# A change to a kernel

A Trainium2 kernel in raw Bass. Each change is traced through the code before it is run; then its result is given, and at the end why.

## The inputs

The reference program's inputs, by name, type and shape:

~~~text
L0_attn_x: float32 [4, 1024, 512]
L0_attn_Wq_down: float32 [512, 192]
L0_attn_q_norm_w: float32 [192]
L0_attn_Wq_up: float32 [192, 2048]
L0_attn_Wq_pe: float32 [192, 1024]
L0_attn_Wkv_down: float32 [512, 128]
L0_attn_kv_norm_w: float32 [128]
L0_attn_Wkv_up: float32 [128, 2048]
L0_attn_Wk_pe: float32 [512, 64]
L0_attn_k_pe_norm_w: float32 [64]
L0_attn_Wo: float32 [2048, 512]
L0_ffn_weight: float32 [512, 512]
L0_ffn_rram_variation: float32 [512, 512]
~~~

## The kernel

This version passes the check below. Parts that the changes do not touch are left out, as marked.

~~~python
from contextlib import ExitStack
import numpy as np
import concourse.bass as bass
from concourse import mybir
F32 = mybir.dt.float32
F32R = mybir.dt.float32r
BF16 = mybir.dt.bfloat16
ALU = mybir.AluOpType
ACT = mybir.ActivationFunctionType
AX_X = mybir.AxisListType.X
NB = 4
NT = 8
NG = 4
# ... lines 14 to 20 stand in the diff
class Line:
    def __init__(self, ctx, nc, name):
        self.sem = ctx.enter_context(nc.semaphore(name))
        self.value = 0
class Task:
    def __init__(self, engine, waits, issue, line, step, after, busy, lag, key):
        self.engine, self.issue, self.line, self.step = engine, issue, line, step
        self.waits = [w for w in waits if w is not None]
        self.after = [w for w in after if w is not None]
        self.busy, self.lag, self.key = busy, lag, key
        self.token = None
class Queues:
    ENGINES = ("tensor", "vector", "scalar", "gpsimd", "sync")
    HOP = {"tensor": 197, "vector": 130, "scalar": 150, "gpsimd": 165, "sync": 100}
    TO_TENSOR = 60
    def __init__(self):
        self.tasks = []
        self.key = 0
    def put(self, engine, waits, issue, line=None, step=1, after=(), busy=100, lag=0, key=None):
        t = Task(engine, waits, issue, line, step, after, busy, lag,
                 (self.key if key is None else key, len(self.tasks)))
        self.tasks.append(t)
        return t
    def order(self):
        left, users = {}, {}
        for t in self.tasks:
            needs = set(t.waits) | set(t.after)
            left[t] = len(needs)
            for w in needs:
                users.setdefault(w, []).append(t)
        open_ = {e: [t for t in self.tasks if t.engine == e and not left[t]] for e in self.ENGINES}
        free = {e: 0.0 for e in self.ENGINES}
        when = {t: 0.0 for t in self.tasks}
        out = {e: [] for e in self.ENGINES}
        for _ in self.tasks:
            at, e = min((max(free[e], min(when[t] for t in open_[e])), e) for e in self.ENGINES if open_[e])
            t = min((t for t in open_[e] if when[t] <= at), key=lambda t: t.key)
            open_[e].remove(t)
            free[e] = at + t.busy
            out[e].append(t)
            if t.line is not None:
                t.line.value += t.step
                t.token = (t.line.sem, t.line.value)
            for u in users.get(t, ()):
                same = t.engine == u.engine and t not in u.waits
                when[u] = max(when[u], free[e] + (0 if same else t.lag + self.HOP[e] + (self.TO_TENSOR if u.engine == "tensor" else 0)))
# ... lines 67 to 70 left out
    def play(self, tasks, eng):
        met = {}
        for t in tasks:
            for w in t.waits:
                sem, value = w.token
                if met.get(id(sem), 0) < value:
                    eng.wait_ge(sem, value)
# ... lines 78 to 81 left out
            if t.line is not None:
                last.then_inc(t.line.sem, t.step)
# ... lines 84 to 101 left out
def dve(n):
    return 69 + 1.04 * n
def dve2(n):
    return 130 + 0.52 * n
def act(n, extra=0):
    return 52 + 0.832 * n + extra
def mm(*cols):
    return sum(n / 2.4 for n in cols)
class Memory:
    def __init__(self, ctx, nc):
# ... lines 112 to 127 left out
        self.rope = own("rope", [128, NT, 2, 64])
        self.WB = own("WB", [128, 2, WBLOB], F32R)
        self.H = own("H", [128, 4, NT * 128], F32R)
        self.L = own("L", [128, 4, NT * 128], F32R)
        self.V = own("V", [128, NT, 256], F32R)
# ... lines 133 to 136 left out
        self.R1 = own("R1", [128, 2, 4, 64])
        self.R2 = own("R2", [128, 2, 4, 64])
        self.QS = own("QS", [128, 2, 4, 2, 64], F32R)
# ... lines 140 to 145 left out
        ctx.enter_context(nc.sbuf_tensor("map", [128, (at - start) // 4], F32))
        self.banks = [ctx.enter_context(nc.psum_tensor(f"bank{i}", [128, 1024], F32)) for i in range(4)]
    def over(self, name, base, at, shape, dt=F32):
        return self.nc.alloc_sbuf_tensor_at(name, shape, dt, offset=self.place[base] + 4 * at)
def token_parts(t, H, L, V, h_v, v_v):
    c = slice(t % NT * 128, (t % NT + 1) * 128)
    out = []
    for a in range(2):
        out.append((H[:, a:4:2, c].bitcast(F32), h_v[t, :, 0:2, a, :]))
        out.append((L[:, a:4:2, c].bitcast(F32), h_v[t, :, 2:4, a, :]))
    out.append((V[:, t % NT, :].bitcast(F32), v_v[t, :, 1024:1280]))
    return out
def prepare(nc, ctx, q, A, sh, hscr, oscr, wscr):
    def sb(name, shape, dt=F32):
        return ctx.enter_context(nc.sbuf_tensor(name, shape, dt))
    def line(name):
        return Line(ctx, nc, "p_" + name)
    put = q.put
    over = sh.over
    wdh = over("wdh", "P", 0, [128, 4, 384], F32R)
    wdl = over("wdl", "P", 1536, [128, 4, 384], F32R)
    wfh = over("wfh", "P", 3072, [128, 4, 512], F32R)
    wfl = over("wfl", "P", 5120, [128, 4, 512], F32R)
    tmp = over("tmp", "P", 7168, [128, 768], F32R)
    pa = over("pa", "P", 7936, [128, 256])
    XH = over("XH", "QH", 0, [128, 2, 512], F32R)
    XL = over("XL", "QH", 1024, [128, 2, 512], F32R)
    XQ = over("XQ", "QL", 0, [128, 2, 512], F32R)
    XN = over("XN", "QL", 1024, [128, 2, 512])
    X = over("X", "QP", 0, [128, 8, 512])
    XG = over("XG", "PH", 0, [128, 2, 512], BF16)
    kv = over("kv", "PH", 512, [128, 2, 256])
    pbw = over("pbw", "PL", 0, [128, 256])
    KR = over("KR", "PL", 256, [128, 3, 3, 64])
    junk = over("junk", "PL", 832, [128, 192])
    CR = over("CR", "ACC", 0, [128, 8, 384])
    OP = over("OP", "ACC", 3072, [128, 2, 512])
    HT = over("HT", "YH", 0, [128, 3, 1280], F32R)
    fw = over("fw", "H", 0, [128, 4, 512])
    fr = over("fr", "H", 2048, [128, 4, 512])
# ... lines 186 to 191 stand in the diff
    tq = over("tq", "L", 3072, [128, 1024])
    ident, rope, H, L, V, WB = sh.ident, sh.rope, sh.H, sh.L, sh.V, sh.WB
    maskf = sb("maskf", [128, 128])
    nw = sb("nw", [128, 384])
    eps = sb("eps", [128, 2])
# ... lines 197 to 202 stand in the diff
    pX, pD, (pF, pC), pW = ([b[:, 0:512], b[:, 512:1024]] for b in sh.banks)
    l_sq = line("sq")
    ld_i = line("ld_i")
    ld_c = line("ld_c")
    ld_f = line("ld_f")
    ld_d = line("ld_d")
    ld_w = line("ld_w")
    ld_wo = line("ld_wo")
    st_w = [line("st_w0"), line("st_w1")]
    ld_x = [line(f"ld_x{i}") for i in range(8)]
    st_h = [line(f"st_h{i}") for i in range(3)]
    st_o = [line(f"st_o{i}") for i in range(2)]
    l_eps, l_nw, l_wdh, l_wdl, l_fw0, l_fw1, l_fw2, l_fw = (line(n) for n in (
        "eps", "nw", "wdh", "wdl", "fw0", "fw1", "fw2", "fw"))
    l_st, l_xn, l_xt, l_xh, l_xl, l_xq = (line(n) for n in ("st", "xn", "xt", "xh", "xl", "xq"))
    l_d, l_f, l_cr, l_o, l_ss, l_cn, l_kp, l_ct, l_hh, l_hl, l_vv = (
        line(n) for n in ("d", "f", "cr", "o", "ss", "cn", "kp", "ct", "hh", "hl", "vv"))
    l_k = line("k")
    l_wt, l_we, l_wc, l_wm, l_wh, l_wl = (line(n) for n in ("wt", "we", "wc", "wm", "wh", "wl"))
    x_tok = {}
    def dma(waits, dst, src, ln, after=()):
        return put("sync", waits, lambda e: e.dma_start(dst, src), ln, 16, after=after,
                   busy=60 + dst.size() / 90, lag=2000)
    def load_x(t, waits):
        x_tok[t] = dma(waits, X[:, t % 8, :], A["x"][t // NT, (t % NT) * 128:(t % NT + 1) * 128, :],
                       ld_x[t % 8])
    q.key = -10
    id_ld = put("scalar", [], lambda e: e.dma_start(ident[:, :], A["ident"]), ld_i, 16, busy=60, lag=2500)
    for t in range(4):
        load_x(t, [])
    d_ld = None
    for lo, n, w in ((0, 192, "Wq_down"), (192, 128, "Wkv_down"), (320, 64, "Wk_pe")):
        d_ld = dma([], wd[:, :, lo:lo + n], A[w].rearrange("(c p) n -> p c n", p=128), ld_d, [d_ld])
    c_ld = None
    for dst, src in (
# ... lines 238 to 240 left out
        (rope[:, :, :, :], A["rope"].rearrange("(n p) a d -> p n a d", p=128)),
        (maskf[:, :], A["mask"]),
    ):
        c_ld = put("scalar", [], lambda e, d=dst, s=src: e.dma_start(d, s), ld_c, 16, after=[c_ld], busy=60,
                   lag=9000)
    f_ld = None
    for dst, w in ((fw, "weight"), (fr, "rram")):
        f_ld = dma([], dst[:, :, :], A[w].rearrange("(c p) n -> p c n", p=128), ld_f, [f_ld])
    for t in range(4, 8):
        load_x(t, [])
    put("gpsimd", [], lambda e: e.memset(eps[:, 0:1], LN_EPS), l_eps)
    for dst, src in ((sh.identb, ident), (sh.identr, ident), (sh.maskb, maskf)):
        consts = put("gpsimd", [id_ld, c_ld], lambda e, d=dst, s=src: e.tensor_copy(d[:, :], s[:, :]), l_k, busy=500)
    eps_t = put("gpsimd", [], lambda e: e.memset(eps[:, 1:2], RMS_EPS), l_eps)
    put("scalar", [eps_t], lambda e: e.activation(junk[:, 0:1], eps[:, 0:1], ACT.Sqrt), l_sq, busy=1500, key=-20)
    nwq = put("vector", [c_ld], lambda e: e.tensor_scalar(nw[:, 0:192], nw[:, 0:192], SCALE, None, ALU.mult),
              l_nw)
    wd_hi = put("scalar", [d_ld], lambda e: e.activation(wdh[:, :, :], wd[:, :, :], ACT.Copy), l_wdh,
                busy=act(1536))
    wd_lo = put("vector", [wd_hi], lambda e: e.tensor_tensor(wdl[:, :, :], wd[:, :, :], wdh[:, :, :],
                                                             ALU.subtract), l_wdl, busy=dve(1536))
    q.key = 0.5
    ternary = []
    for c in range(4):
        g = ternary[c - 2] if c >= 2 else None
        a = put("vector", [f_ld, g], lambda e, c=c: e.tensor_scalar(
            FT[:, c % 2, :], fw[:, c, :], -0.2, -0.6, ALU.is_lt, ALU.mult), l_fw, busy=dve2(512))
        b = put("vector", [f_ld], lambda e, c=c: e.tensor_scalar(
            fw[:, c, :], fw[:, c, :], 0.2, 0.6, ALU.is_gt, ALU.mult), l_fw, busy=dve2(512), after=[a])
        b = put("vector", [a, b], lambda e, c=c: e.tensor_tensor(
            fw[:, c, :], fw[:, c, :], FT[:, c % 2, :], ALU.add), l_fw, busy=dve(512))
        ternary.append(put("vector", [b], lambda e, c=c: e.tensor_tensor(
            fr[:, c, :], fr[:, c, :], fw[:, c, :], ALU.add), l_fw, busy=dve(512)))
    w_free = [None, None]
    w_turn = 0
    for c in range(4):
        bank = pW[w_turn % 2]
        def tr(e, c=c, bank=bank):
            for o in range(4):
                m = e.transpose(bank[:, o * 128:(o + 1) * 128], fr[:, o, c * 128:(c + 1) * 128], ident[:, :])
            return m
        t = put("tensor", ternary + [id_ld, w_free[w_turn % 2]], tr, l_fw1, busy=440)
        h = put("scalar", [t], lambda e, c=c, bank=bank: e.activation(
            wfh[:, c, :], bank[:, :], ACT.Copy, scale=-0.5), l_fw2, busy=act(512))
        f_done = w_free[w_turn % 2] = put("vector", [h], lambda e, c=c, bank=bank: e.scalar_tensor_tensor(
            out=wfl[:, c, :], in0=bank[:, :], scalar=-0.5, in1=wfh[:, c, :], op0=ALU.mult,
            op1=ALU.subtract), l_fw, busy=dve(560))
        w_turn += 1
    T = NB * NT
# ... lines 290 to 301 stand in the diff
        a = put("vector", [y], lambda e: e.tensor_tensor(s[:, 3, :], s[:, 2, :], s[:, 2, :], ALU.mult), l_st,
                busy=busy)
        a = put("vector", [a, v], lambda e: e.tensor_tensor(s[:, 3, :], s[:, 3, :], s[:, 1, :], ALU.mult), l_st,
                busy=busy)
        a = put("vector", [a], lambda e: e.tensor_scalar(s[:, 3, :], s[:, 3, :], -0.5, 1.5, ALU.mult, ALU.add),
                l_st, busy=busy)
        return put("vector", [a], lambda e: e.tensor_tensor(s[:, 4, :], s[:, 2, :], s[:, 3, :], ALU.mult), l_st,
                   busy=busy)
    def stats(quad):
        m = quad % 2
        for k in range(4):
            t = 4 * quad + k
            a = put("vector", [x_tok[t], bn.get(t - 4)], lambda e, t=t, k=k: e.bn_stats(
                ST[:, k, :], X[:, t % 8, :]), l_st, busy=600)
# ... lines 316 to 327 stand in the diff
            for c in range(4):
                m = e.transpose(bank[:, c * 128:(c + 1) * 128], XN[:, t % 2, c * 128:(c + 1) * 128], ident[:, :])
            return m
        xt[t] = put("tensor", [xn[t], id_ld, xq.get(t - 2), xl.get(t - 2)], tr, l_xt, busy=440)
        xh[t] = put("scalar", [xt[t], dmm.get(t - 2)], lambda e: e.activation(
            XH[:, t % 2, :], bank[:, :], ACT.Copy), l_xh, busy=act(512))
        g = put("vector", [xh[t]], lambda e: e.tensor_scalar(
            XG[:, t % 2, :], bank[:, :], 0.33, None, ALU.is_gt), l_xq, busy=dve(512))
        xq[t] = put("vector", [g, xh[t], fmm.get(t - 2)], lambda e: e.scalar_tensor_tensor(
            out=XQ[:, t % 2, :], in0=bank[:, :], scalar=-0.33, in1=XG[:, t % 2, :], op0=ALU.is_lt,
            op1=ALU.subtract), l_xq, busy=dve(512))
        xl[t] = put("vector", [xh[t], dmm.get(t - 2)], lambda e: e.tensor_tensor(
            XL[:, t % 2, :], bank[:, :], XH[:, t % 2, :], ALU.subtract), l_xl, busy=dve(512))
    def project(t):
# ... lines 342 to 344 left out
                xhc, xlc = XH[:, t % 2, c * 128:(c + 1) * 128], XL[:, t % 2, c * 128:(c + 1) * 128]
                e.matmul(bd[:, 0:384], xhc, wdh[:, c, :], start=(c == 0), stop=False)
                e.matmul(bd[:, 0:384], xhc, wdl[:, c, :], start=False, stop=False)
                m = e.matmul(bd[:, 0:384], xlc, wdh[:, c, :], start=False, stop=(c == 3))
            return m
        def ffn(e):
            for c in range(4):
                xc = XQ[:, t % 2, c * 128:(c + 1) * 128]
                e.matmul(pF[:, :], xc, wfh[:, c, :], start=(c == 0), stop=False)
                m = e.matmul(pF[:, :], xc, wfl[:, c, :], start=False, stop=(c == 3))
            return m
        dmm[t] = put("tensor", [xl[t], wd_lo, cr.get(t - 2)], down, l_d, busy=mm(*[384] * 12))
# ... lines 357 to 384 stand in the diff
            (C[:, sl, 128:256], 192, 320, r[1], [vv.get(t - 3)]),
            (KR[:, sl, 0, :], 320, 384, r[2], [kp.get(t - 3)]),
        ):
            a = put("vector", free + more, lambda e, dst=dst, lo=lo, hi=hi, rr=rr: e.scalar_tensor_tensor(
# ... lines 389 to 397 stand in the diff
            (KR[:, sl, 2, 32:64], KR[:, sl, 0, 0:32], rope[:, i, 1, 32:64]),
        ):
            p = put("gpsimd", [a, c_ld, kp.get(t - 3)], lambda e, dst=dst, s0=s0, s1=s1: e.tensor_tensor(
                dst, s0, s1, ALU.mult), l_kp, busy=250, after=[p])
        b = p
        for o in (384, 448):
# ... lines 404 to 420 stand in the diff
            HT[:, sl, 512:1024], pC[:, :], HT[:, sl, 0:512], ALU.subtract), l_hl, busy=dve(512))
# ... lines 422 to 428 stand in the diff
        ldd = wst["ld"]
        for dst, src, w in ((kv[:, :, :], kv_v[:, :, c2], "t"), (ua[:, :], A["Wq_up"][0:128, c4], "t"),
                            (ub[0:64, :], A["Wq_up"][128:192, c4], "t"),
                            (ub[64:128, :], A["Wq_up"][128:192, c4], "t"),
                            (pa[:, :], A["Wq_pe"][0:128, c2], "q"), (pbw[0:64, :], A["Wq_pe"][128:192, c2], "q"),
                            (pbw[64:128, :], A["Wq_pe"][128:192, c2], "q")):
            ldd = dma(wst[w], dst, src, ld_w, [ldd])
        wst["ld"] = ldd
        wo_ld = dma([wst["w"]], wo[:, :, :], wo_v[:, 4 * g:4 * g + 4, :], ld_wo)
        store = stores.get(g + 2)
        blob = WB[:, g % 2, :]
        def bank():
            k = wst["turn"] % 2
            wst["turn"] += 1
            return pW[k], w_free[k], k
        def tr(srcs):
            pk, free, k = bank()
            def go(e):
                for j, src in enumerate(srcs):
                    m = e.transpose(pk[:, j * 128:(j + 1) * 128], src, ident[:, :])
                return m
            wst["p"] = put("tensor", [ldd, id_ld, free], go, l_wt, busy=440, after=[wst["p"]])
            return pk, wst["p"], k
        pk, t0, k = tr([ua[:, h * 128:(h + 1) * 128] for h in range(4)])
        e0 = w_free[k] = put("scalar", [t0, wst["m"]], lambda e, pk=pk: e.activation(
            tq[:, 0:512], pk[:, :], ACT.Copy), l_we, busy=act(512))
        pk, t1, k = tr([ub[:, h * 128:(h + 1) * 128] for h in range(4)])
        e1 = w_free[k] = put("scalar", [t1, wst["m"]], lambda e, pk=pk: e.activation(
            tq[:, 512:1024], pk[:, :], ACT.Copy), l_we, busy=act(512))
        pk, t2, k = tr([kv[:, a, h * 128:(h + 1) * 128] for a in range(2) for h in range(2)])
        e2 = w_free[k] = put("scalar", [t2, wst["m"], wst["w"]], lambda e, pk=pk: e.activation(
            tk[:, :], pk[:, :], ACT.Copy), l_we, busy=act(512))
        wst["t"] = [t2]
        def products(off):
            pk, free, k = bank()
            def go(e):
                for h in range(4):
                    m = e.matmul(pk[:, h * 128:(h + 1) * 128], tq[:, off + h * 128:off + (h + 1) * 128],
                                 tk[:, (h // 2) * 128:(h // 2 + 1) * 128], start=True, stop=True)
                return m
            wst["p"] = put("tensor", [e0, e1, e2, free], go, l_wm, busy=880, after=[wst["p"]])
            return pk, wst["p"], k
        def two_parts(pk, tok, k, hi, lo):
            a = put("scalar", [tok, store], lambda e: e.activation(hi, pk[:, :], ACT.Copy), l_wh,
                    busy=act(512))
# ... lines 474 to 479 stand in the diff
            b = put("scalar", [tok, free], lambda e: e.activation(
                tmp[64:128, off:off + n], src[64:128, :], ACT.Copy), l_wh, busy=act(n))
            c = put("vector", [a, b, store], lambda e: e.tensor_tensor(
                blob[64:128, at:at + n], src[64:128, :], tmp[64:128, off:off + n], ALU.subtract), l_wl,
                busy=dve(n))
            return [a, b, c]
        done = []
        pk, t3, k = products(0)
        done += two_parts(pk, t3, k, blob[:, WMA:WMA + 512], blob[:, WMA + 512:WMA + 1024])
        pk, t4, k = products(512)
        x = stacked(pk, 512, WMB, 0, t4, wst.get("tmp"))
        w_free[k] = x[-1]
        done += x
        wst["m"] = t4
        a = put("scalar", [ldd, store], lambda e: e.activation(blob[:, WQA:WQA + 256], pa[:, :], ACT.Copy), l_wh,
                busy=act(256))
        b = put("vector", [a, store], lambda e: e.tensor_tensor(
            blob[:, WQA + 256:WQA + 512], pa[:, :], blob[:, WQA:WQA + 256], ALU.subtract), l_wl, busy=dve(256))
        x = stacked(pbw, 256, WQB, 512, ldd, wst.get("tmp"))
        done += [a, b] + x
        wst["tmp"] = x[-1]
        wst["q"] = [b, x[-1]]
        for h in range(4):
            pk, free, k = bank()
            w = put("tensor", [e2, wo_ld, free], lambda e, h=h, pk=pk: e.matmul(
# ... lines 505 to 511 stand in the diff
        wst["end"] = done + [w, wst["t"][0]]
    for quad in range(T // 4 + 1):
        if quad < T // 4:
            q.key = 4 * quad
            stats(quad)
            for t in range(4 * quad, 4 * quad + 4):
                q.key = t
                norm(t)
                turn(t)
                project(t)
# ... lines 522 to 556 stand in the diff
    ACC, P, PH, PL, YH, YL = sh.ACC, sh.P, sh.PH, sh.PL, sh.YH, sh.YL
# ... lines 558 to 563 stand in the diff
        "ld_q", "ld_k", "ld_v", "ld_o", "st"))
    l_s, l_mx, l_ex, l_rc, l_sc, l_t, l_ph, l_pl, l_pv, l_yh, l_yl, l_c, l_acc = (line(n) for n in (
        "s", "mx", "ex", "rc", "sc", "t", "ph", "pl", "pv", "yh", "yl", "c", "acc"))
    l_m, l_qh, l_ql, l_r, l_rp, l_qs, l_qq, l_qp = (line(n) for n in (
        "m", "qh", "ql", "r", "rp", "qs", "qq", "qp"))
    N = NB * NG * NT
    def where(n):
        return n // (NG * NT), n // NT % NG, n % NT
    wo = {}
    wb, lq, lk, lv, lo_, st_tok = {}, {}, {}, {}, {}, {}
    ex_tok, sc_tok, slots, slot_last, p_free = {}, {}, {}, {}, {}
    t_tok, pts, pt_lo, pt_pv = {}, {}, {}, {}
    y_lo, c_tok, acc_tok, a_last = {}, {}, {}, {}
    qdone, qpart, q_used, rope_done, qs_tok, tr_last = {}, {}, {}, {}, {}, {}
    state = {"m": None, "S": 0, "P": 0, "pt": 0, "pe_m": None}
    s_free = [None, None]
    def dma(waits, dst, src, ln, after=()):
        return put("sync", waits, lambda e: e.dma_start(dst, src), ln, 16, after=after,
                   busy=60 + dst.size() / 90, lag=2000)
    def load_w(gi, waits):
        wb[gi] = dma(waits + [prep["w"][gi % NG]], WB[:, gi % 2, 0:WO].bitcast(F32), wscr[gi % NG, :, 0:WO], ld_w[gi % 2])
    def load_wo(gi, waits):
        wo[gi] = dma(waits + [prep["w"][gi % NG]], WB[:, gi % 2, WO:].bitcast(F32), wscr[gi % NG, :, WO:], ld_wo[gi % 2])
    h_v = hscr.rearrange("t p (z a n) -> t p z a n", a=2, n=128)
    def load_h(t, waits, a, lines):
        parts = token_parts(t, H, L, V, h_v, hscr)
        waits = waits + [prep["h"][t]]
        first = dma(waits, *parts[2 * a], lines[t % NT])
        return dma(waits, *parts[2 * a + 1], lines[t % NT], [first])
    def load_q(t, waits):
        lq[t] = load_h(t, waits, 0, ld_q)
    def load_k(t, waits):
        lk[t] = load_h(t, waits, 1, ld_k)
    def load_v(t, waits):
        lv[t] = dma(waits + [prep["h"][t]], *token_parts(t, H, L, V, h_v, hscr)[4], ld_v[t % NT])
    def load_o(t, waits):
        lo_[t] = dma(waits + [prep["o"][t]], ACC[:, t % NT, :], oscr[t, :, :], ld_o[t % NT])
    def score(n, h):
# ... lines 602 to 608 left out
        S = pS[slot]
# ... lines 610 to 615 left out
        tok = None
        for lo, hi in cuts:
# ... lines 618 to 628 left out
            waits = [lk[b * NT + t] for t in range(wide // 128)] + [s_free[slot]]
            waits += list(qdone[n // 2][h // 2]) + [qpart[n // 2][i % 2]]
            tok = put("tensor", waits, mul, l_s, busy=mm(*[hi - lo] * 5, 128 if diag else 0), after=[tok, a_last.get(n)])
        a_last[n] = tok
        before = slot_last.get(ps)
# ... lines 634 to 645 left out
    def turn(n, j):
# ... lines 647 to 650 left out
        def tr(e):
# ... lines 652 to 655 left out
        t = put("tensor", [sc_tok[(n, h)] for h in range(4)] + [pt_lo.get(k - 2)], tr, l_t, busy=428,
                after=[t_tok.get(k - 1)])
# ... lines 658 to 660 left out
        hi = put("scalar", [t, pt_pv.get(k - 2)], lambda e: e.activation(
# ... lines 662 to 664 left out
    def weigh(n, j):
# ... lines 666 to 673 left out
        pt_pv[k] = put("tensor", [pt_lo[k], lv[b * NT + j]] + y_free, mul, l_pv, busy=640,
                       after=[pt_pv.get(k - 1)])
        if j == i:
            hi = put("scalar", [pt_pv[k], c_tok.get(n - 2)], lambda e: e.activation(
# ... lines 678 to 680 left out
    def combine(n):
# ... lines 682 to 684 left out
        tok = None
        for h in range(4):
# ... lines 687 to 693 left out
            tok = put("tensor", [y_lo[n], state["m"], wo[n // NT]], mul, l_c, busy=640,
                      after=[tok, state["pe_m"]])
# ... lines 696 to 705 left out
    def up(pr, half):
# ... lines 707 to 710 left out
        tok = None
        for k in range(2):
            def mul(e, k=k):
# ... lines 714 to 718 left out
                e.matmul(o, mh, H[:, QA, c], start=True, stop=False)
                e.matmul(o, mh, L[:, QA, c], start=False, stop=False)
                e.matmul(o, ml, H[:, QA, c], start=False, stop=False)
                e.matmul(o, mb, H[:, QB, c], start=False, stop=False)
                return e.matmul(o, mb, L[:, QB, c], start=False, stop=True)
            tok = put("tensor", [wb[pr // 4], lq[t], lq[t + 1], state["m"]], mul, l_m, busy=545,
                      after=[tok, state["pe_m"]])
        state["pe_m"] = tok
        src = pM[:, :].rearrange("p (h n) -> p h n", h=2)
        b2, h2 = pr % 2, slice(2 * half, 2 * half + 2)
        free = a_last.get(2 * pr - 3)
        hi = put("scalar", [tok, free], lambda e: e.activation(QH[:, b2, h2, :], src, ACT.Copy), l_qh,
                 busy=act(512))
        lo = put("vector", [hi, free], lambda e: e.tensor_tensor(
            QL[:, b2, h2, :], src, QH[:, b2, h2, :], ALU.subtract), l_ql, busy=dve(512))
        state["m"] = lo
        qdone.setdefault(pr, {})[half] = (hi, lo)
        q_used[pr] = tok
    def up_pe(pr):
        b, g, i = where(2 * pr)
        W = WB[:, (pr // 4) % 2, :]
        t = b * NT + i
        tok = None
        for k in range(2):
            def mul(e, k=k):
                c = slice((i + k) * 128, (i + k + 1) * 128)
                o = pM[:, k * 256:(k + 1) * 256]
                wh, wl, ws = W[:, WQA:WQA + 256], W[:, WQA + 256:WQA + 512], W[:, WQB:WQB + 256]
                e.matmul(o, H[:, QA, c], wh, start=True, stop=False)
                e.matmul(o, H[:, QA, c], wl, start=False, stop=False)
                e.matmul(o, L[:, QA, c], wh, start=False, stop=False)
                e.matmul(o, H[:, QB, c], ws, start=False, stop=False)
                return e.matmul(o, L[:, QB, c], ws, start=False, stop=True)
            tok = put("tensor", [wb[pr // 4], lq[t], lq[t + 1], state["m"]], mul, l_m, busy=545,
                      after=[tok, state["pe_m"]])
        state["pe_m"] = tok
# ... lines 755 to 774 stand in the diff
                m = e.transpose(pM[:, h * 128:(h + 1) * 128].bitcast(F32R),
                                QS[:, k, h, :, :].rearrange("p a d -> p (a d)"), identr[:, :])
# ... lines 777 to 783 stand in the diff
        qpart.setdefault(pr, {})[k] = ev
    late = prep["late"]
    q.key = BASE - 7
    for t in range(NT):
        lq[t] = lk[t] = lv[t] = None
        load_o(t, late)
    for gi in range(2):
        wb[gi] = wo[gi] = None
    for n in range(-3, N + 1):
        b, g, i = where(n)
        q.key = BASE + n + 0.1
        if n % 2 and 0 <= n + 3 < N:
            up_pe((n + 3) // 2)
        if 0 <= n - 1 < N:
            q.key = BASE + n + 0.2
            combine(n - 1)
        if n % 2 and 0 <= n + 3 < N:
            q.key = BASE + n + 0.3
            up((n + 3) // 2, 0)
            q.key = BASE + n + 0.6
            up((n + 3) // 2, 1)
        if n % 2 == 0 and 0 <= n + 2 < N:
            q.key = BASE + n + 0.3
            turn_pe((n + 2) // 2, 0)
            turn_pe((n + 2) // 2, 1)
        if 0 <= n + 1 < N:
            for h in range(4):
                q.key = BASE + n + 0.05 + 0.2 * h
                score(n + 1, h)
        if 0 <= n < N:
            for j in range(i + 1):
                q.key = BASE + n + 0.9 * j / (i + 1)
                turn(n, j)
                q.key = BASE + n + 0.9 * (j + 1) / (i + 1) - 0.5
                weigh(n, j)
            q.key = BASE + n + 0.9
# ... lines 820 to 833 left out
    q.key = 1e6
# ... lines 835 to 838 left out
def build(nc, A, out):
    hscr = nc.dram_tensor("hscr", [NB * NT, 128, 1280], F32).ap()
    oscr = nc.dram_tensor("oscr", [NB * NT, 128, 512], F32).ap()
    wscr = nc.dram_tensor("wscr", [NG, 128, WBLOB], F32).ap()
    with ExitStack() as ctx:
        sh = Memory(ctx, nc)
        q = Queues()
        prep = prepare(nc, ctx, q, A, sh, hscr, oscr, wscr)
# ... lines 847 to 852 left out
def constants():
# ... lines 854 to 856 left out
    rope = np.stack([np.concatenate([cos, cos], 1), np.concatenate([-sin, sin], 1)], 1).astype(np.float32)
# ... lines 858 to 875 left out
~~~

## The check

Each version is built for the chip and then run in the instruction-level simulator with its race detector on. The run must end, and the outputs must be finite and agree with the reference within bounds. A version can fail by a data race, a semaphore race, a deadlock, NaN or inf, wrong values, a read of memory that it has not written, or a refusal by the build. The simulator fills memory that was never written with NaN and refuses most reads of bytes that still belong to an earlier tile. The race detector takes semaphore waits and drains, with what follows from them, as order. Queue order serves between TensorE's matmuls and transposes, except in the row-tile case below; on another engine it does not order a compute instruction's write after an earlier compute instruction's read, whatever the distance. It also counts as data races, when nothing orders them, two engines on one PSUM bank and 32-partition quadrant, reads included; two matmuls from different row tiles of one tiling mode into one bank and quadrant; and two Pool instructions in which different Q7 cores both read or both write the same 16 partitions, the cores being counted from each operand's start partition. A wait on an engine's compute instruction covers its earlier compute instructions. Most reads of SBUF or PSUM bytes last written under another tensor's name are refused, padding included.

## Change 1, to the kernel above

~~~diff
--- before.py
+++ after.py
@@ -14,7 +14,9 @@
 QA, KA, QB, KB = range(4)
 WMA, WMB, WQA, WQB, WO = 0, 1024, 1536, 2048, 2304
 WBLOB = 6400
-BASE = 100
+BASE = 38
+NLAST = 4
+POOLH = ()
 SCALE = float(192) ** -0.5
 LN_EPS = 1e-5
 RMS_EPS = 1e-6
@@ -186,6 +188,7 @@
     FT = over("FT", "V", 0, [128, 2, 512])
     wo = over("wo", "V", 0, [128, 4, 512])
     wd = over("wd", "L", 0, [128, 4, 384])
+    WC = over("WC", "L", 0, [128, 2, 512])
     ua = over("ua", "L", 1536, [128, 512])
     ub = over("ub", "L", 2048, [128, 512])
     tk = over("tk", "L", 2560, [128, 512])
@@ -197,6 +200,7 @@
     ST = sb("ST", [128, 4, 6])
     MV = sb("MV", [128, 2, 4, 2])
     SM = sb("SM", [128, 2, 5, 4])
+    NM = sb("NM", [128, 2, 4])
     SS = sb("SS", [128, 2, 12])
     RM = sb("RM", [128, 2, 5, 12])
     C = sb("C", [128, 3, 512])
@@ -290,12 +294,19 @@
     rstd, xn, xq, xt, xh, xl, dmm, fmm, cr, od = ({} for _ in range(10))
     cn, kp, ct, hh, hl, vv, rms, ostore, hstore, sqd = ({} for _ in range(10))
     normed = {}
-    bn, oe = {}, {}
+    bn, oe, cb = {}, {}, {}
+    l_od, l_wlp = line("od"), line("wlp")
+    l_kbs, l_vhs, l_vvd = line("kbs"), line("vhs"), line("vvd")
     l_oe = line("oe")
-    ld_h = line("ld_h")
-    def newton(s, var, eps_c, add, busy, first, free, n):
+    ld_h, ld_l = line("ld_h"), line("ld_l")
+    h_v = hscr.rearrange("t p (z a n) -> t p z a n", a=2, n=128)
+    def tile_parts(t):
+        return token_parts(t, H, L, V, h_v, hscr)
+    roots = []
+    def newton(s, var, eps_c, add, busy, first, free):
         r = put("scalar", [first, eps_t, free], lambda e: e.activation(
             s[:, 0, :], var, ACT.Sqrt, bias=eps_c), l_sq, busy=200)
+        roots.append(r)
         v = put("vector", [first, free], lambda e: e.tensor_scalar(s[:, 1, :], var, add, None, ALU.add), l_st,
                 busy=busy)
         y = put("vector", [r], lambda e: e.reciprocal(s[:, 2, :], s[:, 0, :]), l_st, busy=busy)
@@ -316,12 +327,15 @@
             bn[t] = put("vector", [a, xn.get(t - 8)], lambda e, k=k: e.bn_aggr(MV[:, m, k, :], ST[:, k, :]),
                         l_st, busy=80)
         rstd[quad] = newton(SM[:, m, :, :], MV[:, m, :, 1], eps[:, 0:1], LN_EPS, 75, bn[4 * quad + 3],
-                            xn.get(4 * quad - 5), 4)
+                            xn.get(4 * quad - 5))
+        rstd[quad] = put("vector", [rstd[quad]], lambda e: e.scalar_tensor_tensor(
+            out=NM[:, m, :], in0=MV[:, m, :, 0], scalar=-1.0, in1=SM[:, m, 4, :], op0=ALU.mult, op1=ALU.mult),
+            l_st, busy=75)
     def norm(t):
         m, k = (t // 4) % 2, t % 4
-        xn[t] = put("vector", [rstd[t // 4], xt.get(t - 2)], lambda e: e.tensor_scalar(
-            XN[:, t % 2, :], X[:, t % 8, :], MV[:, m, k, 0:1], SM[:, m, 4, k:k + 1], ALU.subtract, ALU.mult),
-            l_xn, busy=dve2(512), after=[xn.get(t - 1)])
+        xn[t] = put("scalar", [rstd[t // 4], xt.get(t - 2)], lambda e: e.activation(
+            XN[:, t % 2, :], X[:, t % 8, :], ACT.Identity, bias=NM[:, m, k:k + 1], scale=SM[:, m, 4, k:k + 1]),
+            l_xn, busy=act(512, 235), after=[xn.get(t - 1)])
     def turn(t):
         bank = pX[t % 2]
         def tr(e):
@@ -357,28 +371,35 @@
         fmm[t] = put("tensor", [xq[t], f_done, oe.get(t - 1)], ffn, l_f, busy=mm(*[512] * 8))
         cr[t] = put("scalar", [dmm[t], normed.get(t - 8)], lambda e: e.activation(
             CR[:, t % 8, :], bd[:, 0:384], ACT.Copy), l_cr, busy=act(384))
-        oe[t] = put("scalar", [fmm[t], ostore.get(t - 2)], lambda e: e.activation(
+        if t >= T - NLAST:
+            oe[t] = od[t] = put("vector", [fmm[t], bn[t], xn[t]], lambda e: e.tensor_tensor(
+                X[:, t % 8, :], pF[:, :], X[:, t % 8, :], ALU.add), l_od, busy=dve(512))
+            ostore[t] = dma([od[t]], oscr[t, :, :], X[:, t % 8, :], st_o[t % 2])
+            return
+        oe[t] = put("scalar", [fmm[t], od.get(t - 2)], lambda e: e.activation(
             OP[:, t % 2, :], pF[:, :], ACT.Copy), l_oe, busy=act(512))
-        od[t] = put("gpsimd", [oe[t]], lambda e: e.tensor_tensor(
-            OP[:, t % 2, :], OP[:, t % 2, :], X[:, t % 8, :], ALU.add), l_o, busy=1225)
-        ostore[t] = dma([od[t]], oscr[t, :, :], OP[:, t % 2, :], st_o[t % 2])
+        od[t] = put("gpsimd", [oe[t], bn[t], xn[t]], lambda e: e.tensor_tensor(
+            X[:, t % 8, :], OP[:, t % 2, :], X[:, t % 8, :], ALU.add), l_o, busy=1225)
+        ostore[t] = dma([od[t]], oscr[t, :, :], X[:, t % 8, :], st_o[t % 2])
         if t + 8 < T:
-            load_x(t + 8, [od[t], bn[t], xn[t]])
+            load_x(t + 8, [ostore[t]])
     def squares(t):
         k, m = t % 4, (t // 4) % 2
         for j, (lo, hi) in enumerate(((0, 192), (192, 320), (320, 384))):
-            sqd[t] = put("scalar", [cr[t], rms.get(t // 4 - 2), sqd.get(t, sqd.get(t - 1))],
+            sqd[t] = put("scalar", [cr[t], rms.get(t - 8), sqd.get(t, sqd.get(t - 1))],
                          lambda e, j=j, lo=lo, hi=hi: e.activation(
                 junk[:, 0:hi - lo], CR[:, t % 8, lo:hi], ACT.Square, scale=float(hi - lo) ** -0.5,
                 accum_out=SS[:, m, 3 * k + j:3 * k + j + 1]), l_ss, busy=act(hi - lo, 180))
-    def rms_quad(quad):
-        m = quad % 2
-        rms[quad] = newton(RM[:, m, :, :], SS[:, m, :], eps[:, 1:2], RMS_EPS, 80, sqd[4 * quad + 3],
-                           normed.get(4 * quad - 5), 12)
+    def rms_part(quad, k0, k1):
+        m, c = quad % 2, slice(3 * k0, 3 * k1)
+        tok = newton(RM[:, m, :, c], SS[:, m, c], eps[:, 1:2], RMS_EPS, 80, sqd[4 * quad + k1 - 1],
+                     normed.get(4 * quad - 5))
+        for k in range(k0, k1):
+            rms[4 * quad + k] = tok
     def compress(t):
         m, k, i, sl = (t // 4) % 2, t % 4, t % NT, t % 3
         r = [RM[:, m, 4, 3 * k + j:3 * k + j + 1] for j in range(3)]
-        free = [rms[t // 4], nwq, ct.get(t - 3)]
+        free = [rms[t], nwq, ct.get(t - 3)]
         a = cn.get(t - 1)
         for dst, lo, hi, rr, more in (
             (C[:, sl, 0:128], 0, 128, r[0], []), (C[:, sl, 256:320], 128, 192, r[0], []),
@@ -389,9 +410,14 @@
                 out=dst, in0=CR[:, t % 8, lo:hi], scalar=rr, in1=nw[:, lo:hi], op0=ALU.mult, op1=ALU.mult),
                 l_cn, busy=dve(hi - lo), after=[a])
         cn[t] = normed[t] = a
-        kb = put("gpsimd", [a, ct.get(t - 3)], lambda e: e.tensor_copy(C[:, sl, 320:384], C[:, sl, 256:320]),
-                 l_kp, busy=350)
-        p = kb
+        if t >= T - NLAST:
+            kb = put("scalar", [a, ct.get(t - 3)], lambda e: e.activation(
+                C[:, sl, 320:384], C[:, sl, 256:320], ACT.Copy), l_kbs, busy=150)
+            p = None
+        else:
+            p = kb = put("gpsimd", [a, ct.get(t - 3)], lambda e: e.tensor_copy(
+                C[:, sl, 320:384], C[:, sl, 256:320]), l_kp, busy=350)
+        cb[t] = kb
         for dst, s0, s1 in (
             (KR[:, sl, 1, :], KR[:, sl, 0, :], rope[:, i, 0, :]),
             (KR[:, sl, 2, 0:32], KR[:, sl, 0, 32:64], rope[:, i, 1, 0:32]),
@@ -404,17 +430,22 @@
             b = put("gpsimd", [p, ct.get(t - 3)], lambda e, o=o: e.tensor_tensor(
                 C[:, sl, o:o + 64], KR[:, sl, 1, :], KR[:, sl, 2, :], ALU.add), l_kp, busy=280, after=[b])
         kp[t] = b
-        vh = put("gpsimd", [a, hstore.get(t - 3)], lambda e: e.tensor_copy(
-            HT[:, sl, 1024:1152], C[:, sl, 128:256]), l_vv, busy=550)
-        vv[t] = put("gpsimd", [vh], lambda e: e.tensor_tensor(
-            HT[:, sl, 1152:1280], C[:, sl, 128:256], HT[:, sl, 1024:1152], ALU.subtract), l_vv, busy=430)
+        if t >= T - NLAST:
+            vh = put("scalar", [a, hstore.get(t - 3)], lambda e: e.activation(
+                HT[:, sl, 1024:1152], C[:, sl, 128:256], ACT.Copy), l_vhs, busy=200)
+        else:
+            vh = put("gpsimd", [a, hstore.get(t - 3)], lambda e: e.tensor_copy(
+                HT[:, sl, 1024:1152], C[:, sl, 128:256]), l_vv, busy=550)
+        vv[t] = put("vector" if t >= T - NLAST else "gpsimd", [vh, hstore.get(t - 3)], lambda e: e.tensor_tensor(
+            HT[:, sl, 1152:1280], C[:, sl, 128:256], HT[:, sl, 1024:1152], ALU.subtract),
+            l_vvd if t >= T - NLAST else l_vv, busy=dve(128) if t >= T - NLAST else 430)
     def turn_c(t):
         sl = t % 3
         def tr(e):
             for c in range(4):
                 m = e.transpose(pC[:, c * 128:(c + 1) * 128], C[:, sl, c * 128:(c + 1) * 128], ident[:, :])
             return m
-        ct[t] = put("tensor", [cn[t], kp[t], hl.get(t - 1), id_ld], tr, l_ct, busy=440)
+        ct[t] = put("tensor", [cn[t], kp[t], cb[t], hl.get(t - 1), id_ld], tr, l_ct, busy=440)
         hh[t] = put("scalar", [ct[t], hstore.get(t - 3)], lambda e: e.activation(
             HT[:, sl, 0:512], pC[:, :], ACT.Copy), l_hh, busy=act(512))
         hl[t] = put("vector", [hh[t]], lambda e: e.tensor_tensor(
@@ -422,7 +453,7 @@
         hstore[t] = dma([hl[t], vv[t]], hscr[t, :, :], HT[:, sl, :].bitcast(F32), st_h[sl])
     wo_v = A["Wo"].rearrange("(h v) n -> v h n", v=128)
     kv_v = A["Wkv_up"].rearrange("p (a n) -> p a n", a=2)
-    wst = {"t": [], "m": None, "w": ternary[-1], "q": [], "p": None, "store": {}, "ld": None, "turn": w_turn}
+    wst = {"t": [], "m": None, "w": ternary[-1], "q": [], "p": None, "store": {}, "copy": 0, "cp": [wd_lo, wd_lo], "ld": None, "turn": w_turn}
     def weights(g):
         stores = wst["store"]
         c4, c2 = slice(512 * g, 512 * g + 512), slice(256 * g, 256 * g + 256)
@@ -474,6 +505,16 @@
             w_free[k] = put("vector", [a, store], lambda e: e.tensor_tensor(lo, pk[:, :], hi, ALU.subtract),
                             l_wl, busy=dve(512))
             return [a, w_free[k]]
+        def two_parts_pool(pk, tok, k, hi, lo):
+            s = wst["copy"] % 2
+            wst["copy"] += 1
+            a = put("scalar", [tok, wst["cp"][s]], lambda e: e.activation(WC[:, s, :], pk[:, :], ACT.Copy), l_wh,
+                    busy=act(512))
+            b = w_free[k] = put("scalar", [tok, store], lambda e: e.activation(hi, pk[:, :], ACT.Copy), l_wh,
+                                busy=act(512))
+            c = wst["cp"][s] = put("gpsimd", [a, b, store], lambda e: e.tensor_tensor(lo, WC[:, s, :], hi, ALU.subtract),
+                                   l_wlp, busy=1225)
+            return [a, b, c]
         def stacked(src, n, at, off, tok, free):
             a = put("scalar", [tok, store], lambda e: e.activation(
                 blob[0:64, at:at + n], src[0:64, :], ACT.Copy), l_wh, busy=act(n))
@@ -505,7 +546,7 @@
                 pk[:, :], tk[:, 256 + (h // 2) * 128:384 + (h // 2) * 128], wo[:, h, :], start=True, stop=True),
                 l_wm, busy=860, after=[wst["p"]])
             wst["p"] = w
-            done += two_parts(pk, w, k, blob[:, WO + 512 * h:WO + 512 * h + 512],
+            done += (two_parts_pool if h % 2 in POOLH else two_parts)(pk, w, k, blob[:, WO + 512 * h:WO + 512 * h + 512],
                               blob[:, WO + 2048 + 512 * h:WO + 2560 + 512 * h])
         wst["w"] = w
         stores[g] = dma(done, wscr[g, :, :], blob.bitcast(F32), st_w[g % 2])
@@ -522,35 +563,44 @@
                 squares(t)
         if 1 <= quad:
             q.key = 4 * quad
-            rms_quad(quad - 1)
+            for k0, k1 in ((0, 4),) if quad < T // 4 else ((0, 2), (2, 4)):
+                rms_part(quad - 1, k0, k1)
             for t in range(4 * quad - 4, 4 * quad):
-                q.key = t + 4.5
+                q.key = t + 5.5
                 compress(t)
                 turn_c(t)
+        if quad == 3:
+            q.key = 20
+            early_h = None
+            for t in range(NT):
+                for j in (0, 2):
+                    early_h = dma([hstore[t], f_done], *tile_parts(t)[j], ld_h, [early_h])
         if 1 <= quad <= NG:
             q.key = 4 * quad + 6
             weights(NG - quad)
         if quad == NG:
-            q.key = 4 * quad + 7
-            first = None
-            h_v = hscr.rearrange("t p (z a n) -> t p z a n", a=2, n=128)
+            q.key = 28
+            early_l = None
             for t in range(NT):
-                for dst, src in token_parts(t, H, L, V, h_v, hscr):
-                    first = dma([hstore[t], wd_hi, wd_lo, f_done] + wst["end"], dst, src, ld_h, [first])
+                for j in (1, 3, 4):
+                    early_l = dma([hstore[t], wd_hi, wd_lo] + wst["end"], *tile_parts(t)[j], ld_l, [early_l])
     return {
-        "early": [dmm[T - 1], fmm[T - 1], xt[T - 1], xq[T - 1], xl[T - 1], cr[T - 1], oe[T - 1], od[T - 1], sqd[T - 1], first,
+        "banks": [dmm[T - 1], fmm[T - 1], xq[T - 1], xl[T - 1], cr[T - 1], oe[T - 1], early_h, early_l, consts] + w_free
+        + wst["end"],
+        "roots": roots,
+        "early": [dmm[T - 1], fmm[T - 1], xt[T - 1], xq[T - 1], xl[T - 1], cr[T - 1], oe[T - 1], od[T - 1], sqd[T - 1], early_h, early_l,
                   consts] + w_free + wst["end"],
         "late": [normed[T - 1], kp[T - 1], vv[T - 1], hl[T - 1], hstore[T - 3], hstore[T - 2], hstore[T - 1], ostore[T - 2],
                  ostore[T - 1]],
-        "h": hstore, "o": ostore, "w": wst["store"],
+        "h": hstore, "o": [ostore[t] for t in range(T)], "w": wst["store"],
     }
 def attend(nc, ctx, q, sh, prep, hscr, oscr, wscr, out):
     def line(name):
         return Line(ctx, nc, "a_" + name)
     early = prep["early"]
-    gate = {e: q.put(e, early, None, busy=0, key=q.key) for e in q.ENGINES}
-    def put(engine, waits, issue, line=None, step=1, after=(), busy=100, lag=0):
-        return q.put(engine, waits, issue, line, step, list(after) + [gate[engine]], busy, lag)
+    gate = {e: q.put(e, prep["banks"] if e == "tensor" else early, None, busy=0, key=(BASE - 10)) for e in q.ENGINES}
+    def put(engine, waits, issue, line=None, step=1, after=(), busy=100, lag=0, key=None):
+        return q.put(engine, waits, issue, line, step, list(after) + [gate[engine]], busy, lag, key)
     nm, sm, rc = (ctx.enter_context(nc.sbuf_tensor(n, [128, 8], F32)) for n in ("nm", "sm", "rc"))
     ident, identr, identb, maskb, rope = sh.ident, sh.identr, sh.identb, sh.maskb, sh.rope
     WB, H, L, V = sh.WB, sh.H, sh.L, sh.V
@@ -558,6 +608,9 @@
     QH, QL, QP, QS, R1, R2 = sh.QH, sh.QL, sh.QP, sh.QS, sh.R1, sh.R2
     pS, pT = sh.banks[0:2], [sh.banks[3][:, 0:512], sh.banks[2][:, 0:512]]
     pY, pM = sh.banks[2][:, 512:1024], sh.banks[3][:, 512:1024]
+    l_rv, l_tab = line("rv"), line("tab")
+    put("scalar", prep["roots"], lambda e: e.activation(sm[:, 0:1], rope[:, 0, 0, 0:1], ACT.Exp), l_tab, busy=1400,
+        key=BASE - 9)
     ld_w = [line("ld_w0"), line("ld_w1")]
     ld_wo = [line("ld_wo0"), line("ld_wo1")]
     ld_q, ld_k, ld_v, ld_o, st = ([line(f"{n}{i}") for i in range(NT)] for n in (
@@ -755,20 +808,21 @@
         src = pM[:, :].rearrange("p (t h d) -> p t h d", t=2, h=4)
         def tab(a, lo, hi):
             return rope[:, i:i + 2, a, lo:hi].unsqueeze(2).to_broadcast([128, 2, 4, hi - lo])
-        prev = rope_done.get(pr - 1)
-        a = put("vector", [tok, prev], lambda e: e.tensor_tensor(
+        prev = [rope_done.get(pr - 1)] if pr else prep["o"][-4:]
+        a = put("vector", [tok] + prev, lambda e: e.tensor_tensor(
             R1[:, :, :, :], src, tab(0, 0, 64), ALU.mult), l_r, busy=dve(512))
-        a = put("vector", [tok, prev], lambda e: e.tensor_tensor(
+        a = put("vector", [tok] + prev, lambda e: e.tensor_tensor(
             R2[:, :, :, 0:32], src[:, :, :, 32:64], tab(1, 0, 32), ALU.mult), l_r, busy=dve(256), after=[a])
-        a = put("vector", [tok, prev], lambda e: e.tensor_tensor(
+        a = put("vector", [tok] + prev, lambda e: e.tensor_tensor(
             R2[:, :, :, 32:64], src[:, :, :, 0:32], tab(1, 32, 64), ALU.mult), l_r, busy=dve(256), after=[a])
         state["m"] = a
-        r = put("gpsimd", [a], lambda e: e.tensor_tensor(
-            R1[:, :, :, :], R1[:, :, :, :], R2[:, :, :, :], ALU.add), l_rp, busy=1225)
+        eng, ln, busy = ("gpsimd", l_rp, 1225) if pr else ("vector", l_rv, dve(512))
+        r = put(eng, [a], lambda e: e.tensor_tensor(
+            R1[:, :, :, :], R1[:, :, :, :], R2[:, :, :, :], ALU.add), ln, busy=busy)
         hi = put("scalar", [r, tr_last.get(pr - 1)], lambda e: e.activation(
             QS[:, :, :, 0, :], R1[:, :, :, :], ACT.Copy), l_qs, busy=act(512, 40))
-        rope_done[pr] = qs_tok[pr] = put("gpsimd", [hi, tr_last.get(pr - 1)], lambda e: e.tensor_tensor(
-            QS[:, :, :, 1, :], R1[:, :, :, :], QS[:, :, :, 0, :], ALU.subtract), l_rp, busy=1225)
+        rope_done[pr] = qs_tok[pr] = put(eng, [hi, tr_last.get(pr - 1)], lambda e: e.tensor_tensor(
+            QS[:, :, :, 1, :], R1[:, :, :, :], QS[:, :, :, 0, :], ALU.subtract), ln, busy=busy)
     def turn_pe(pr, k):
         def tr(e):
             for h in range(4):
@@ -777,7 +831,7 @@
             return m
         tok = put("tensor", [qs_tok[pr], state["m"]], tr, l_qq, busy=240, after=[state["pe_m"]])
         tr_last[pr] = state["pe_m"] = tok
-        ev = put("scalar", [tok, a_last.get(2 * pr - 3)], lambda e: e.activation(
+        ev = put("scalar", [tok, a_last.get(2 * pr - 3)] + ([] if pr else prep["o"][-8:]), lambda e: e.activation(
             QP[:, pr % 2, :, k * 128:(k + 1) * 128], pM[:, :].rearrange("p (h n) -> p h n", h=4), ACT.Copy),
             l_qp, busy=act(512))
         state["m"] = ev
~~~

### Trace

1. Hunks in order.
 - Constants: `BASE` becomes 38, `NLAST = 4`, `POOLH = ()`.
 - New `WC` over L floats 0..1023 and new `NM` [128,2,4].
 - `newton` loses `n`, and `roots` collects its Sqrt tasks.
 - `stats` writes NM; `norm` moves to ScalarE.
 - `project`: the sum goes in place into X, on VectorE for t >= 28; `oe` waits `od.get(t-2)`; `ostore` reads X; `load_x` waits `ostore[t]`.
 - `rms` is keyed by token, with `rms_part`.
 - `compress`: for the last four tokens kb, vh and vv move off GpSimd; `ct` waits `cb`.
 - `two_parts_pool` is added.
 - Early H loads at quad 3, L and V at quad 4, on `ld_h` and `ld_l`.
 - Separate tensor gate `banks`; a warming Exp writes `sm`.
 - `up_pe`: pair 0 on VectorE, with `prep["o"][-4:]`; `turn_pe` gets `prep["o"][-8:]`.

2. `WC` and the pool path: `h % 2 in POOLH` is never true, so no WC byte is touched. Closed.

3. NM. Is it overwritten while ScalarE still uses it? NM[:, m] is rewritten two quads later. `newton` takes `xn.get(4*quad-5)` as `free`: for quad 2 this is xn[3], the last reader of slot 0. The task `v` waits on it on the vector queue, and NM follows through the waited chain. MV: `bn_aggr` waits `xn.get(t-8)`, which waited on the `rstd` that now means the NM write, so its MV read is past. Bias and scale are [128,1] fp32 operands, legal for ScalarE. Closed.

4. `rms_part`. At quad = 8 it runs (0,2) then (2,4) for quad 7: columns 0:6 wait sqd[29], columns 6:12 wait sqd[31]. `free` is normed[23], the last reader of RM slot 1. For squares, token t waits `rms.get(t-8)`, so SS is free. Every `rms[t]` exists before `compress(t)`. Closed.

5. In-place sum, bytes. `od[t]` waits `bn[t]` and `xn[t]`, both readers of X[t%8]. `oe[t]` waits `od[t-2]`, the reader of OP[t%2]. The load of t+8 waits `ostore[t]`. For t >= 28 VectorE reads pF after `fmm[t]`, and `fmm[t+1]` waits `oe[t]`. The data is ordered.

6. Last four in `compress`. kb on ScalarE waits `a` and `ct.get(t-3)`; `ct[t]` waits `cb[t]`. vh waits `a`, and vv on VectorE waits vh. For t = 31 the write of C 128:256 waits vv[28], which implies the scalar read. `p = None` is filtered by `after`. `hstore` waits vv and hl. Closed.

7. Early loads. H receives parts 0 and 2 at quad 3, when hstore[0..7] exist from quads 1 and 2. The earlier owners fw and fr end with `f_done`, which follows the last transposes. L and V wait `wd_hi`, `wd_lo` and `wst["end"]`; FT precedes `wo_ld` through `ternary[-1]`, which leads to `w`. The reads use the own names H, L, V. `ld_h` totals 256 and only its last token is waited on. Closed.

8. Gates and the warming Exp. The tensor gate drops `xt`, `od` and `sqd`; its banks are still covered by xq, xl, cr, oe and `w_free`. The Exp reads rope after the scalar gate, which waits `consts`, itself after `c_ld`. Sqrt increments on `l_sq` come in queue order from one engine. The order of each queue comes from one common topological schedule, so no cycle appears.

9. R1, R2, QS and QP beneath X. X is 4096 floats; QP holds 2048, R1 and R2 512 each, QS 1024. If they lie contiguously (placement lines are left out), slots 0..3 (tokens 24..27) lie over QP and slots 4..7 (28..31) over R1, R2 and QS. The last readers of X are now DMAs, so waiting for `o[-8:]` and `o[-4:]` is the right set of bytes.

10. Semaphore for those DMAs. `ostore[t]` is on `st_o[t % 2]`, 16 per store. Token 24 is the 13th on st_o0: value 208; 26 gives 224, 28 gives 240, 30 gives 256. Does anything make store 24 finish before store 26 starts? Previously `[fmm[t], ostore.get(t - 2)]` did: oe[26] waited for store 24, then od[26], then store 26. The change replaces that wait with `od.get(t - 2)`, which only shows that the sum is made, not that the store has landed.

11. Can another wait restore it? For t < 24, `load_x(t + 8, [ostore[t]])` puts a wait on the sync queue. By the busy figures it becomes ready about 2.9 µs after store t begins (788 busy plus 2000 and 100), while two tiles of TensorE work take about 7 µs, so it should precede store t+2 and order it. For t = 24 to 31, `if t + 8 < T` is false or the function has returned. Store 26 waits only od[26] (oe[26], bn[26], xn[26]); stores 28 and 30 wait only VectorE sums. The X slots depend on `ostore[t-8]`, never on `ostore[t-2]`. None of the stores 24, 26, 28 and 30 waits directly for another.

12. Is an intermediate value ever waited on? `load_o` has `late` first, with ostore[30] and ostore[31] at 256, so its smaller values are already met. But `[tok] + prev` in `up_pe(0)` lists ostore[28] first: VectorE waits st_o0 >= 240 before 256. `turn_pe(0, 0)` lists ostore[24] first: ScalarE waits st_o0 >= 208, then 224, 240, 256, and likewise on st_o1. `play` emits waits in list order, and no earlier scalar wait on st_o is printed.

13. The Trainium skill's DMA page states that two DMAs in flight sharing one semaphore let a wait pass on the later one's engine completions, and that sharing the issuing engine does not order completion. So, unless something orders the two stores, st_o0 >= 240 can be met partly by increments of store 30. The later wait for 256 on each line protects the bytes, so no data race follows; unless something orders the stores, the intermediate wait itself remains ambiguous.

14. Weighing: bytes, banks, engines and values close in steps 2 to 9. The remaining fault is the lost `ostore(t-2)` wait, met by the new waits on intermediate st_o values for tokens 24 to 29. It lies in the dependency graph, not in a chance timing, although a detector that accepts one queue's stores as ordered would let it through. The forecast is a semaphore race.

Verdict before the run: it fails with a semaphore race (chance of passing: 34 in 100).

### Result

The version passed the check.

## Why change 1 passed

A near version failed with a data race:

~~~text
RaceCondition: Single-core race (core 0)
WRITE(R1_62) without proper synchronization with prior op READ(X_81) that updates p_st_o0 to 240, but this WRITE only waited on p_st_o0 >= 224. The prior op is SDMA packets on HWDGE queue of SP (qSPDynamicHW) engines 0,1,2,3,4,5,6,7,8,9,10,11,12,13,14,15 (#164 on engine 0).
Prior Instruction I-440 :  SP DMACopy wait:S[p_od]>=1 out=[dt.float32@oscr_set+1835008:[[512, 128], [1, 512]]] in=[dt.float32@X_81_set+2048:[[4096, 128], [1, 512]]] queue=qSPDynamicHW mode=Copy oob_is_err=True cce_op=AluOpType.bypass single_packet=False ant_dge_precooked=True  update:S[p_st_o0]+=16
[cut]
~~~

From that version to this one:

~~~diff
--- before.py
+++ after.py
@@ -593,5 +593,5 @@
         "late": [normed[T - 1], kp[T - 1], vv[T - 1], hl[T - 1], hstore[T - 3], hstore[T - 2], hstore[T - 1], ostore[T - 2],
                  ostore[T - 1]],
-        "h": hstore, "o": ostore, "w": wst["store"],
+        "h": hstore, "o": [ostore[t] for t in range(T)], "w": wst["store"],
     }
 def attend(nc, ctx, q, sh, prep, hscr, oscr, wscr, out):
@@ -809,10 +809,10 @@
         def tab(a, lo, hi):
             return rope[:, i:i + 2, a, lo:hi].unsqueeze(2).to_broadcast([128, 2, 4, hi - lo])
-        prev = rope_done.get(pr - 1)
-        a = put("vector", [tok, prev], lambda e: e.tensor_tensor(
+        prev = [rope_done.get(pr - 1)] if pr else prep["o"][-4:]
+        a = put("vector", [tok] + prev, lambda e: e.tensor_tensor(
             R1[:, :, :, :], src, tab(0, 0, 64), ALU.mult), l_r, busy=dve(512))
-        a = put("vector", [tok, prev], lambda e: e.tensor_tensor(
+        a = put("vector", [tok] + prev, lambda e: e.tensor_tensor(
             R2[:, :, :, 0:32], src[:, :, :, 32:64], tab(1, 0, 32), ALU.mult), l_r, busy=dve(256), after=[a])
-        a = put("vector", [tok, prev], lambda e: e.tensor_tensor(
+        a = put("vector", [tok] + prev, lambda e: e.tensor_tensor(
             R2[:, :, :, 32:64], src[:, :, :, 0:32], tab(1, 32, 64), ALU.mult), l_r, busy=dve(256), after=[a])
         state["m"] = a
@@ -832,5 +832,5 @@
         tok = put("tensor", [qs_tok[pr], state["m"]], tr, l_qq, busy=240, after=[state["pe_m"]])
         tr_last[pr] = state["pe_m"] = tok
-        ev = put("scalar", [tok, a_last.get(2 * pr - 3)], lambda e: e.activation(
+        ev = put("scalar", [tok, a_last.get(2 * pr - 3)] + ([] if pr else prep["o"][-8:]), lambda e: e.activation(
             QP[:, pr % 2, :, k * 128:(k + 1) * 128], pM[:, :].rearrange("p (h n) -> p h n", h=4), ACT.Copy),
             l_qp, busy=act(512))
~~~

The easiest place to break was the reuse of X. The old kernel's last X readers were compute tasks; now `ostore[t] = dma([od[t]], oscr[t, :, :], X[:, t % 8, :], st_o[t % 2])` reads X, while the gate's `early` lists `od[T - 1]` and no store.

The near version shows the result. Its message names WRITE(R1_62) against READ(X_81) updating `p_st_o0` to 240, with only 224 waited for. The DRAM offset 1835008 is 28 × 65536, and the source offset 2048 is slot 4: store 28. There `prev` was `rope_done.get(pr - 1)`, None for pair 0.

Here `prep["o"][-4:]` makes VectorE wait for stores 28 to 31, ending at 256 on both lines, before R1 and R2 are written; QS follows through `r`. `prep["o"][-8:]` does the same for QP over slots 0 to 3; that hazard was not run. The list in the return makes both slices possible.

The deciding rule, from the check and the message, is that a compute engine's write over a DMA's source must be ordered after that DMA by semaphore waits or drains, with what follows from them; here that is a wait covering the DMA's increment. The Trainium skill's DMA page warns that an intermediate count on a semaphore shared by DMAs in flight together can be met by a later DMA's increments, but all of 256 means that every store has finished.

The trace in hindsight. Step 14 went wrong: step 13's "the intermediate wait itself remains ambiguous" was raised to a failure although step 11 had shown only that none of the stores 24, 26, 28 and 30 waits directly for another. It was assumed, unchecked, that the detector reports a semaphore race when several stores from the SP queue share `st_o`. The check does not say so, and the run raised none. The near message names DMA packets by queue and engine; an increment that a wait did not count races only when it is ordered neither after the wait nor after the increments that the wait counted, so a shared `st_o` is not by itself a race.

The printed waits were enough for the bytes: the lists end at tokens 30 and 31, so every intermediate wait is followed by 256 before the write, as step 13 itself says. On the chip the skill's warning about a partial count stands, but the bytes of R1, R2, QS and QP do not depend on it.

Step 9 had the deciding overlay and waits right, and should have carried the verdict. Step 11's "about 7 µs" counts only the projection matmuls; with two 440 ns transposes per tile, two tiles take about 9 µs. The second possible fault, bytes over X, is absent from this version.

To carry over. When a buffer becomes the source of a DMA store, look for a wait on the store itself before each overlaid name's first write by a compute engine. If stores share a semaphore, ask whether each increment that an intermediate wait did not count is ordered after that wait, or after the increments that it counted, before calling that wait a failure.
